# A change to a kernel

A Trainium2 kernel in Tile for eight cores. Each change is traced through the code before it is run; then its result is given, and at the end why.

## The inputs

From the reference program:

~~~python
kernel_name = 'mk_decoder_postln_d1_seqx_r8_0bb897'
~~~

The reference program's inputs, by name, type and shape, before any split over the cores:

~~~text
x: bfloat16 [8, 256, 128]
ctx_1024: bfloat16 [8, 1601, 128]
L0_attn_Wq: bfloat16 [128, 128]
L0_attn_Wk: bfloat16 [128, 128]
L0_attn_Wv: bfloat16 [128, 128]
L0_attn_Wp: bfloat16 [128, 128]
L0_attn_pos_emb_k: bfloat16 [256, 8]
L0_xattn_Wq: bfloat16 [128, 128]
L0_xattn_Wk: bfloat16 [128, 128]
L0_xattn_Wv: bfloat16 [128, 128]
L0_xattn_Wo: bfloat16 [128, 128]
L0_ffn_Wr: bfloat16 [128, 8]
L0_ffn_W1: bfloat16 [8, 128, 512]
L0_ffn_W2: bfloat16 [8, 512, 128]
~~~

## The kernel

This version passes the check below.

~~~python
from concourse import mybir
import concourse.bass as bass
from concourse.libnrt import PhysicalAddress, get_dma_mask_from_physical, logical_to_physical_core_id
BF = mybir.dt.bfloat16
F32 = mybir.dt.float32
F16 = mybir.dt.float16
U32 = mybir.dt.uint32
AF = mybir.ActivationFunctionType
OP = mybir.AluOpType
AX = mybir.AxisListType
PSUM = bass.MemoryType.PSUM
END = object()
GROUP = [list(range(8))]
C = 128
NCH = 2
NB = C // 16
NKT = 13
PREP = (1, 1, 2, 0, 1, 0, 1, 0, 1, 0, 1, 0, 0, 0, 0, 1, 1, 1, 1)
NEXT = (0, 0, 0, 0, 0, 0, 0, 0, 0, 0, 1, 0, 1, 1, 1, 1, 1, 1, 1, 1, 1, 1)
EARLY = 3
SC = 1.0 / (8.0 ** 0.5)
_DBG = False
def input_shard_spec():
    s = ("core_a", "core_b", "hbm")
    return {"x": (s, None, None), "ctx_1024": (s, None, None)}
def kernel(tc, ins, outs):
    nc = tc.nc
    with tc.tile_pool(name="cp", bufs=1) as cp, tc.tile_pool(
        name="wp", bufs=2
    ) as wp, tc.tile_pool(
        name="big", bufs=3, space=PSUM
    ) as pbig, tc.tile_pool(name="ms", bufs=1, space=PSUM) as pms, tc.tile_pool(
        name="ac", bufs=1, space=PSUM
    ) as pac:
        with tc.manual_schedule(engines={mybir.EngineType.PE}):
            _body(tc, nc, ins, outs, cp, wp, pbig, pms, pac)
def _body(tc, nc, ins, outs, cp, wp, pbig, pms, pac):
    V, S, G, T = nc.vector, nc.scalar, nc.gpsimd, nc.tensor
    def dump(name, ap):
        if _DBG:
            d = nc.dram_tensor("dbg_" + name, list(ap.shape), ap.dtype)
            nc.sync.dma_start(out=d[:], in_=ap)
    def load(eng, n, src, shape):
        t = cp.tile(shape, BF, name=n)
        eng.dma_start(out=t[:], in_=src)
        return t
    x_tok = load(nc.sync, "x_tok", ins["x"][0].rearrange("(c p) d -> p c d", p=C), [C, NCH, 128])
    wq = load(nc.scalar, "wq", ins["L0_attn_Wq"][:, :], [128, 128])
    wk = load(nc.sync, "wk", ins["L0_attn_Wk"][:, :], [128, 128])
    posn = load(nc.scalar, "posn", ins["L0_attn_pos_emb_k"].rearrange("(t p) d -> p t d", p=128), [128, 2, 8])
    wv = load(nc.sync, "wv", ins["L0_attn_Wv"][:, :], [128, 128])
    ctx = cp.tile([128, NKT, 128], BF, name="ctx")
    cin = ins["ctx_1024"][0]
    nc.sync.dma_start(out=ctx[:, 0:12, :], in_=cin[0:1536, :].rearrange("(p k) d -> p k d", p=128))
    xk = load(nc.scalar, "xk", ins["L0_xattn_Wk"][:, :], [128, 128])
    nc.sync.dma_start(out=ctx[0:65, 12, :], in_=cin[1536:1601, :])
    xv = load(nc.sync, "xv", ins["L0_xattn_Wv"][:, :], [128, 128])
    wr = load(nc.sync, "wr", ins["L0_ffn_Wr"][:, :], [128, 8])
    warm = cp.tile([128, 512], BF, name="warm")
    V.memset(warm[:], 0.0)
    tab = cp.tile([1, 8], F32, name="tab")
    S.activation(tab[:], warm[0:1, 0:8], AF.Exp)
    pwm = pac.tile([128, 512], F32, name="pwm", tag="acc")
    def spin(n):
        for _ in range(n):
            T.matmul(pwm[:], warm[:, 0:128], warm[:], start=True, stop=True)
    idb = cp.tile([128, 128], BF, name="idb")
    idf = cp.tile([128, 128], F32, name="idf")
    idh = cp.tile([128, 128], F16, name="idh")
    G.memset(idf[:], 1.0)
    G.affine_select(out=idf[:], in_=idf[:], pattern=[[-1, 128]], compare_op=OP.is_equal, fill=0.0, base=0, channel_multiplier=1)
    V.tensor_copy(idb[:], idf[:])
    r4 = cp.tile([8, 4, 32], BF, name="r4")
    G.memset(r4[:], 1.0)
    G.affine_select(out=r4[:], in_=r4[:], pattern=[[-8, 4], [1, 32]], compare_op=OP.is_equal, fill=0.0, base=0, channel_multiplier=-1)
    mj = cp.tile([128, 16], F32, name="mj")
    G.memset(mj[:], SC)
    G.affine_select(out=mj[:], in_=mj[:], pattern=[[8, 16]], compare_op=OP.is_ge, fill=0.0, base=-120, channel_multiplier=1)
    G.affine_select(out=mj[:], in_=mj[:], pattern=[[-8, 16]], compare_op=OP.is_ge, fill=0.0, base=127, channel_multiplier=-1)
    m16 = cp.tile([128, 16], F32, name="m16")
    G.memset(m16[:], 1.0)
    G.affine_select(out=m16[:], in_=m16[:], pattern=[[-8, 16]], compare_op=OP.is_ge, fill=0.0, base=0, channel_multiplier=1)
    G.affine_select(out=m16[:], in_=m16[:], pattern=[[8, 16]], compare_op=OP.is_ge, fill=0.0, base=7, channel_multiplier=-1)
    mh = cp.tile([128, 8, 16], BF, name="mh")
    V.tensor_tensor(out=mh[:], in0=m16[:, 0:8].unsqueeze(2).broadcast_to([128, 8, 16]), in1=m16[:, 8:16].unsqueeze(2).broadcast_to([128, 8, 16]), op=OP.add)
    WqS = cp.tile([128, 4, 4, 8, 4], BF, name="WqS")
    xq = load(nc.gpsimd, "xq", ins["L0_xattn_Wq"][:, :], [128, 128])
    wp_ = load(nc.gpsimd, "wp_", ins["L0_attn_Wp"][:, :], [128, 128])
    xo = load(nc.gpsimd, "xo", ins["L0_xattn_Wo"][:, :], [128, 128])
    vs = cp.tile([128, 2, 16, 32], BF, name="vs")
    G.memset(vs[:], 0.0)
    G.memset(vs[:, :, :, 16:17], 1.0)
    v2 = cp.tile([128, NKT, 16, 32], BF, name="v2")
    G.memset(v2[:, 0:5], 0.0)
    G.memset(WqS[:], 0.0)
    G.memset(v2[:, 5:NKT], 0.0)
    G.memset(v2[:, :, :, 16:17], 1.0)
    epsc = cp.tile([C, 1], F32, name="epsc")
    G.memset(epsc[:], -0.5)
    spin(4)
    xT = cp.tile([128, 256], BF, name="xT")
    px = pms.tile([128, 256], BF, name="px", tag="ms")
    for c in range(NCH):
        T.transpose(px[:, c * C:(c + 1) * C], x_tok[:, c, :], idb[:])
    V.tensor_copy(xT[:], px[:])
    pw = pbig.tile([128, 3, 128], BF, name="pw", tag="big")
    T.transpose(pw[:, 0, :], wq[:], idb[:])
    WqT = cp.tile([128, 128], BF, name="WqT")
    V.tensor_copy(WqT[:], pw[:, 0, :])
    wqR = cp.tile([128, 16, 16, 8], BF, name="wqR")
    for g in range(2):
        V.tensor_copy(wqR[:, g * 8:g * 8 + 8], WqT[:, g * 64:g * 64 + 64].rearrange("p (h d) -> p h d", d=8).unsqueeze(2).broadcast_to([128, 8, 16, 8]))
    eT = cp.tile([8, 512], BF, name="eT")
    ptx = cp.tile([128, 496], BF, name="ptx")
    kh = cp.tile([128, 256], BF, name="kh")
    kl = cp.tile([128, 256], BF, name="kl")
    WkT = cp.tile([128, 128], BF, name="WkT")
    WvT = cp.tile([128, 128], BF, name="WvT")
    V.tensor_copy(idh[:], idf[:])
    def prefix():
        T.transpose(pw[:, 1, :], wk[:], idb[:])
        S.copy(WkT[:], pw[:, 1, :])
        pet = pac.tile([8, 256], BF, name="pet", tag="acc")
        for t in range(2):
            T.transpose(pet[:, t * 128:(t + 1) * 128], posn[:, t, :], idb[:])
        for o, n, i0 in ((127, 128, 128), (255, 128, 0), (0, 127, -128), (383, 128, -127)):
            src = pet[:, i0:i0 + n] if i0 >= 0 else pet[:, -i0:1 - i0].broadcast_to([8, n])
            S.activation(eT[:, o:o + n], src, AF.Copy, scale=2.0)
        pk = pms.tile([128, 256], F32, name="pk", tag="ms")
        T.matmul(pk[:], WkT[:], xT[:], start=True, stop=True)
        S.copy(kh[:], pk[:])
        V.tensor_tensor(out=kl[:], in0=pk[:], in1=kh[:], op=OP.subtract)
        yield
        pp = pac.tile([128, 496], F32, name="pp", tag="acc")
        for k in range(4):
            for g in range(4):
                jr = 4 * g + k
                T.matmul(pp[32 * g:32 * g + 32, :], r4[:, k, :], eT[:, jr:jr + 496], start=(k == 0), stop=(k == 3), skip_group_check=True, tile_position=(0, 32 * g))
        S.copy(ptx[:], pp[:])
        yield
    def late_consts():
        negm = cp.tile([128, 1], F32, name="negm")
        V.tensor_reduce(out=negm[:], in_=idf[:, 1:128:4], axis=AX.X, op=OP.add, negate=True)
        tri = cp.tile([C, C], BF, name="tri")
        G.memset(tri[:], 1.0)
        G.affine_select(out=tri[:], in_=tri[:], pattern=[[1, C]], compare_op=OP.is_ge, fill=0.0, base=0, channel_multiplier=-1)
        ones = cp.tile([C, C], BF, name="ones")
        G.memset(ones[:], 1.0)
        iot = cp.tile([C, 8], F32, name="iot")
        G.iota(iot[:], pattern=[[1, 8]], base=0, channel_multiplier=0, allow_small_or_imprecise_dtypes=True)
        rlt = cp.tile([8, 8, 8], F32, name="rlt")
        G.memset(rlt[:], 1.0)
        G.affine_select(out=rlt[:], in_=rlt[:], pattern=[[1, 8], [-1, 8]], compare_op=OP.is_gt, fill=0.0, base=0, channel_multiplier=0)
        pid = G.partition_id()
        before = cp.tile([8, 8], F32, name="before")
        G.tensor_copy(before[:], rlt[:].rearrange("a p r -> a (p r)")[:, bass.ds(pid * 8, 8)])
        return negm, tri, ones, iot, before
    negm, tri, ones, iot, before = late_consts()
    WF = cp.tile([128, 2, 128], F32, name="WF")
    wrF = cp.tile([128, 8], F32, name="wrF")
    ctxT = cp.tile([128, NKT * 128], BF, name="ctxT")
    NK = 1536 + 65
    kS = cp.tile([128, 4, NK], BF, name="kS")
    onek = cp.tile([32, NK], BF, name="onek")
    G.memset(onek[:], 1.0)
    kT = [cp.tile([128, 1024], BF, name="kTa"), cp.tile([128, NK - 1024], BF, name="kTb")]
    XkT = cp.tile([128, 128], BF, name="XkT")
    XvT = cp.tile([128, 128], BF, name="XvT")
    XqT = cp.tile([128, 128], BF, name="XqT")
    km = cp.tile([128, 4], F32, name="km")
    w12 = []
    def prep():
        pw = pac.tile([128, 6, 128], BF, name="pw2", tag="acc")
        T.transpose(pw[:, 0, :], xk[:], idb[:])
        T.transpose(pw[:, 1, :], xv[:], idb[:])
        T.transpose(pw[:, 5, :], wv[:], idb[:])
        S.copy(XkT[:], pw[:, 0, :])
        pc = pbig.tile([128, 1024], BF, name="pc", tag="big")
        for kt in range(8):
            T.transpose(pc[:, kt * 128:kt * 128 + 128], ctx[:, kt, :], idb[:])
        S.copy(ctxT[:, 0:1024], pc[:])
        yield
        pc = pms.tile([128, NK - 1024], BF, name="pc1", tag="ms")
        for kt in range(8, NKT):
            m = 128 if kt < 12 else 65
            T.transpose(pc[:, (kt % 8) * 128:(kt % 8) * 128 + m], ctx[0:m, kt, :], idb[0:m, 0:m])
        S.copy(ctxT[:, 1024:NK], pc[:])
        S.copy(XvT[:], pw[:, 1, :])
        S.copy(WvT[:], pw[:, 5, :])
        yield
        for half in range(2):
            o, n = (0, 1024) if half == 0 else (1024, NK - 1024)
            pq = pbig.tile([128, 1024], F32, name="pq", tag="big")
            for a in range(0, n, 512):
                b = min(n, a + 512)
                T.matmul(pq[:, a:b], XkT[:], ctxT[:, o + a:o + b], start=True, stop=True)
            S.copy(kT[half][:], pq[:, 0:n])
            for c in range(4):
                for t in range(2):
                    (nc.sync if t else nc.gpsimd).dma_start(out=kS[t:128:4, c, o:o + n], in_=kT[half][32 * c:32 * c + 32, :])
            yield
        for t in range(2, 4):
            nc.sync.dma_start(out=kS[t:128:4, :, :], in_=onek[:].unsqueeze(1).broadcast_to([32, 4, NK]))
        w12.append(load(nc.sync, "w1", ins["L0_ffn_W1"].rearrange("e d f -> d e f"), [128, 8, 512]))
        w12.append(load(nc.sync, "w2", ins["L0_ffn_W2"].rearrange("e (t f) d -> f e t d", f=128), [128, 8, 4, 128]))
        pv = pms.tile([128, 2, 128], F32, name="pv", tag="ms")
        for t in range(2):
            T.matmul(pv[:, t, :], xT[:, t * 128:(t + 1) * 128], WvT[:], start=True, stop=True)
        pvr = pv[:].rearrange("p t (h d) -> p t h d", d=8)
        V.tensor_copy(vs[:, :, :, 0:8], pvr)
        V.tensor_tensor(out=vs[:, :, :, 8:16], in0=pvr, in1=vs[:, :, :, 0:8], op=OP.subtract)
        yield
        T.transpose(pw[:, 2, :], xq[:], idb[:])
        T.transpose(pw[:, 3, :], wp_[:], idb[:])
        T.transpose(pw[:, 4, :], xo[:], idb[:])
        for u in range(2):
            S.copy(WqS[:, :, :, :, u], pw[:, 2, :].rearrange("p (c r d) -> p c r d", c=4, d=8))
        S.copy(XqT[:], pw[:, 2, :])
        S.copy(WF[:], pw[:, 3:5, :])
        G.tensor_copy(wrF[:], wr[:])
        yield
        for k0 in range(0, NKT, 4):
            nk = min(4, NKT - k0)
            m = 128 if nk == 4 else 65
            pq = pac.tile([128, 4, 128], F32, name="pqv", tag="acc")
            for k in range(nk):
                T.matmul(pq[0:m, k, :], ctxT[:, (k0 + k) * 128:(k0 + k) * 128 + m], XvT[:], start=True, stop=True)
            part = (kT[0][:, 0:512], kT[0][:, 512:1024], kT[1][:], km[:, 0:3])[k0 // 4]
            V.tensor_reduce(out=km[:, k0 // 4:k0 // 4 + 1], in_=part, axis=AX.X, op=OP.max, apply_absolute_value=True)
            S.copy(v2[0:m, k0:k0 + nk, :, 0:8], pq[0:m, 0:nk, :].rearrange("p k (h d) -> p k h d", d=8))
            yield
    unsafe = [cp.tile([1, 1], mybir.dt.int32, name=f"unsafe_{i}") for i in range(NCH)]
    accs = [None] * NCH
    crossing = []
    x1 = [cp.tile([C, 128], F32, name=f"x1_{i}") for i in range(NCH)]
    qS = [cp.tile([128, 4, C], BF, name=f"qS_{i}") for i in range(NCH)]
    x2 = [cp.tile([C, 128], F32, name=f"x2_{i}") for i in range(NCH)]
    oh = cp.tile([C, NCH, 8], BF, name="oh")
    ohf = cp.tile([C, NCH, 8], F32, name="ohf")
    x22 = [cp.tile([C, 128], F32, name=f"x22_{i}") for i in range(NCH)]
    ohT = cp.tile([8, NCH, C], F32, name="ohT")
    lim = cp.tile([C, NCH], F32, name="lim")
    fo = [cp.tile([C, 128], F32, name=f"fo_{i}") for i in range(NCH)]
    call = cp.tile([8, 8, 1], F32, name="call")
    land = cp.tile([C, NCH, 8, 128], BF, name="land")
    mine = [cp.tile([C, 128], BF, name=f"mine_{i}") for i in range(NCH)]
    G.memset(land[:], 0.0)
    def layernorm(dst, src):
        st = wp.tile([C, 6], F32, name="bnst")
        mv = wp.tile([C, 2], F32, name="bnmv")
        rs = wp.tile([C, 1], F32, name="bnrs")
        V.bn_stats(out=st[:], in_=src)
        V.bn_aggr(out=mv[:], in_=st[:])
        V.tensor_scalar(out=rs[:], in0=mv[:, 1:2], scalar1=1e-5, scalar2=None, op0=OP.add)
        G.tensor_tensor(out=rs[:], in0=rs[:], in1=epsc[:], op=OP.pow)
        V.tensor_scalar(out=dst, in0=src, scalar1=mv[:, 0:1], scalar2=rs[:], op0=OP.subtract, op1=OP.mult)
    def attn_out(pa, k, res, dst, sp=0):
        ac = wp.tile([128, 4, C], F32, name=f"ac{k}")
        V.tensor_copy(ac[:], pa[:])
        hot(2 * sp)
        yield
        pt = pms.tile([C, 4, 128], F32, name="pd", tag="ms")
        for c in range(4):
            T.transpose(pt[:, c, :], ac[:, c, :], idf[:])
        hot(2 * sp)
        pv = pt[:].rearrange("p c (r i) -> p c r i", i=32)
        rd = wp.tile([C, 4, 4], F32, name=f"rd{k}")
        V.reciprocal(out=rd[:], in_=pv[:, :, :, 16])
        rb = rd[:].unsqueeze(3).broadcast_to([C, 4, 4, 8])
        y = wp.tile([C, 4, 4, 8], F32, name=f"y{k}")
        if k == 0:
            V.tensor_reduce(out=y[:], in_=pv[:, :, :, 0:16].rearrange("p c r (u d) -> p c r d u", u=2), axis=AX.X, op=OP.add)
            V.tensor_tensor(out=y[:], in0=y[:], in1=rb, op=OP.mult)
        else:
            V.tensor_tensor(out=y[:], in0=pv[:, :, :, 0:8], in1=rb, op=OP.mult)
        yield
        pyt = pms.tile([128, C], F32, name="pyt", tag="ms")
        T.transpose(pyt[:], y[:].rearrange("p c r d -> p (c r d)"), idf[:])
        yT = wp.tile([128, C], F32, name=f"yT{k}")
        V.tensor_copy(yT[:], pyt[:])
        hot(sp)
        yield
        pr = pms.tile([C, 128], F32, name="pr", tag="ms")
        T.matmul(pr[:], yT[:], WF[:, k, :], start=True, stop=True)
        hot(5 * sp)
        xr = wp.tile([C, 128], F32, name=f"xr{k}")
        V.tensor_tensor(out=xr[:], in0=pr[:], in1=res, op=OP.add)
        layernorm(dst, xr[:])
    def self_chunk(i):
        cs = slice(i * C, (i + 1) * C)
        HB = NB // 2
        qb = [wp.tile([128, HB, 16, 16], F16, name=f"qb{z}") for z in range(2)]
        qm = [wp.tile([128, 2, HB, 8, 16], BF, name=f"qm{z}") for z in range(2)]
        pq = pms.tile([128, C], F32, name="pqs", tag="ms")
        T.matmul(pq[:], WqT[:], xT[:, cs], start=True, stop=True)
        qh = wp.tile([128, C], BF, name="qh")
        ql = wp.tile([128, C], BF, name="ql")
        V.tensor_scalar(out=qh[:], in0=pq[:], scalar1=SC, scalar2=None, op0=OP.mult)
        V.scalar_tensor_tensor(out=ql[:], in0=pq[:], scalar=SC, in1=qh[:], op0=OP.mult, op1=OP.subtract)
        def mask_q(z):
            for u, q in enumerate((qh, ql)):
                (G if i else V).tensor_tensor(
                    out=qm[z][:, u],
                    in0=q[:, z * 64:z * 64 + 64].rearrange("p (b j) -> p b j", j=16).unsqueeze(2).broadcast_to([128, HB, 8, 16]),
                    in1=mh[:].unsqueeze(1).broadcast_to([128, HB, 8, 16]),
                    op=OP.mult,
                )
        def mask_qb(z, h0, n, src):
            V.tensor_tensor(
                out=qb[z][:, :, h0:h0 + n, :].rearrange("p b h j -> p h b j"),
                in0=src[:, :, z * 64:z * 64 + 64].rearrange("p h (b j) -> p h b j", j=16),
                in1=mj[:].unsqueeze(1).unsqueeze(1).broadcast_to([128, n, HB, 16]),
                op=OP.mult,
            )
        mask_q(0)
        yield
        for g in range(2):
            pqb = pbig.tile([128, 8, C], F32, name="pqb", tag="big")
            for h in range(8):
                T.matmul(pqb[:, h, :], wqR[:, g * 8 + h].rearrange("p j d -> p (j d)"), xT[:, cs], start=True, stop=True)
            for z in range(2):
                mask_qb(z, g * 8, 8, pqb)
            yield
        mask_q(1)
        et = wp.tile([128, 2, 16, C], F16, name="et")
        def flip(u, e):
            pt = (pms if i == 0 or crossing else pbig).tile([128, 2, 2, 2, 128], F16, name="pt", tag="ms" if i == 0 or crossing else "big")
            for t in range(2):
                for b2 in range(2):
                    for hh in range(2):
                        T.transpose(pt[:, t, b2, hh, :], e[:, hh, b2, t * 128:(t + 1) * 128], idh[:])
            ev = et[:].rearrange("p t h (b j) -> p t b h j", j=16)
            for t in range(2):
                V.tensor_copy(ev[:, t, u * 2:u * 2 + 2], pt[:, t].rearrange("p b g (h j) -> p b (g h) j", j=16))
        prev = None
        for u in range(NB // 2):
            pbt = pbig.tile([128, 2, 2, 256], F32, name="pb0", tag="big")
            pb = [pbt[:, 0], pbt[:, 1]]
            for b2 in range(2):
                b = u * 2 + b2
                s0 = i * C + b * 16
                for hh in range(2):
                    T.matmul(pb[hh][:, b2, :], qb[b // HB][:, b % HB, hh * 8:hh * 8 + 8, :].rearrange("p h j -> p (h j)"), ptx[:, 240 - s0:496 - s0], start=(b2 == 0), stop=False, skip_group_check=True)
            yield
            for b2 in range(2):
                b = u * 2 + b2
                for k, (qi, kk) in enumerate(((0, kh), (1, kh), (0, kl))):
                    for hh in range(2):
                        p = slice(hh * 64, hh * 64 + 64)
                        T.matmul(pb[hh][:, b2, :], qm[b // HB][p, qi, b % HB].rearrange("p h j -> p (h j)"), kk[p, :], start=False, stop=(k == 2), skip_group_check=True)
            e = wp.tile([128, 2, 2, 256], F16, name="e")
            mx = [wp.tile([128, 2], F32, name=f"mx{hh}") for hh in range(2)]
            for hh in range(2):
                V.tensor_reduce(out=mx[hh][:], in_=pb[hh], axis=AX.X, op=OP.max, negate=True)
            for hh in range(2):
                for b2 in range(2):
                    S.activation(e[:, hh, b2, :], pb[hh][:, b2, :], AF.Exp, bias=mx[hh][:, b2:b2 + 1])
            yield
            if prev is not None:
                flip(*prev)
                yield
            prev = (u, e)
        flip(*prev)
        yield
        pa = pms.tile([128, 4, C], F32, name="pa", tag="ms")
        for t in range(2):
            for c in range(4):
                for r in range(4):
                    h = 4 * c + r
                    T.matmul(pa[32 * r:32 * r + 32, c, :], vs[:, t, h, :], et[:, t, h, :], start=(t == 0 and c == 0), stop=(t == 1), skip_group_check=True, tile_position=(0, 32 * r))
        yield
        yield from attn_out(pa, 0, x_tok[:, i, :], x1[i][:])
        yield
        px1 = pms.tile([128, C], F32, name="px1", tag="ms")
        T.transpose(px1[:], x1[i][:], idf[0:C, 0:C])
        x1T = wp.tile([128, 2, C], BF, name="x1T")
        V.tensor_copy(x1T[:, 0], px1[:])
        V.tensor_tensor(out=x1T[:, 1], in0=px1[:], in1=x1T[:, 0], op=OP.subtract)
        yield
        pqp = pac.tile([128, C], F32, name="pqp", tag="acc") if i == 0 else pms.tile([128, C], F32, name="pqp", tag="ms")
        T.matmul(pqp[:], XqT[:], x1T[:, 0], start=True, stop=True)
        qk = wp.tile([128, 1], F32, name="qk")
        V.tensor_reduce(out=qk[:], in_=pqp[:], axis=AX.X, op=OP.max, apply_absolute_value=True)
        V.tensor_tensor(out=qk[:], in0=qk[:], in1=km[:, 3:4], op=OP.mult)
        pq2 = pms.tile([128, 4, C], F32, name="pq2", tag="ms")
        for c in range(4):
            for u in range(2):
                T.matmul(pq2[:, c, :], WqS[:, c].rearrange("p r d t -> p (r d t)"), x1T[:, u], start=(u == 0), stop=(u == 1))
        q2h = wp.tile([128, 4, C], BF, name="q2h")
        V.tensor_copy(q2h[:], pq2[:])
        V.scalar_tensor_tensor(out=qS[i][:], in0=q2h[:], scalar=negm[:], in1=pq2[:], op0=OP.mult, op1=OP.add)
        pb = (pac if i == 0 else pms).tile([1, 16], F32, name="pbd", tag="acc" if i == 0 else "ms")
        T.matmul(pb[:], qk[:], m16[:], start=True, stop=True)
        bm = wp.tile([1, 1], F32, name="bm")
        V.tensor_reduce(out=bm[:], in_=pb[:], axis=AX.X, op=OP.max)
        V.tensor_scalar(out=unsafe[i][:], in0=bm[:], scalar1=60.0 / SC, scalar2=None, op0=OP.is_gt)
        yield
    def guard(i):
        val = nc.values_load(unsafe[i][0:1, 0:1], engines=(mybir.EngineType.PE, mybir.EngineType.DVE), min_val=0, max_val=1)
        with tc.If(val > 0, preferred_fallthrough_block=False):
            mxs = wp.tile([C, 16, 2], F32, name="mxs")
            for c in range(4):
                for r in range(4):
                    for half, (o, n) in enumerate(((0, 1024), (1024, NK - 1024))):
                        p = pbig.tile([C, 1024], F32, name="pmx", tag="big")
                        for a in range(0, n, 512):
                            b = min(n, a + 512)
                            T.matmul(p[:, a:b], qS[i][32 * r:32 * r + 32, c, :], kS[32 * r:32 * r + 32, c, o + a:o + b], start=True, stop=True)
                        V.tensor_reduce(out=mxs[:, 4 * c + r, half:half + 1], in_=p[:, 0:n], axis=AX.X, op=OP.max)
            Mx = wp.tile([C, 16, 32], F32, name="Mx")
            V.memset(Mx[:], 0.0)
            V.tensor_reduce(out=Mx[:, :, 2], in_=mxs[:], axis=AX.X, op=OP.max, negate=True)
            pm = pbig.tile([128, 4, C], F32, name="pmt", tag="big")
            for c in range(4):
                T.transpose(pm[:, c, :], Mx[:, 4 * c:4 * c + 4, :].rearrange("p r i -> p (r i)"), idf[:])
            V.tensor_tensor(out=qS[i][:], in0=qS[i][:], in1=pm[:], op=OP.add)
    def cross():
        def av(i, kt, es):
            if kt == 0:
                accs[i] = pac.tile([128, 4, C], F32, name="pa2", tag="acc")
            pa = accs[i]
            m = 128 if kt < 12 else 65
            for c in range(4):
                for r in range(4):
                    T.matmul(pa[32 * r:32 * r + 32, c, :], v2[0:m, kt, 4 * c + r, :], es[r // 2][0:m, r % 2, c, :],
                             start=(kt == 0 and c == 0), stop=(kt == NKT - 1), skip_group_check=True, tile_position=(0, 32 * r))
        prev = None
        for i in range(NCH):
            guard(i)
            for kt in range(NKT):
                m = 128 if kt < 12 else 65
                pbs = [pbig.tile([128, 2, 4, C], F32, name="pbx", tag="big") for _ in range(2)]
                for c in range(4):
                    for r in range(4):
                        T.matmul(pbs[r // 2][0:m, r % 2, c, :], kS[32 * r:32 * r + 32, c, kt * 128:kt * 128 + m], qS[i][32 * r:32 * r + 32, c, :],
                                 start=True, stop=True, skip_group_check=True)
                es = []
                for rp in range(2):
                    e = wp.tile([128, 2, 4, C], BF, name="ex", bufs=5)
                    S.activation(e[0:m], pbs[rp][0:m], AF.Exp, scale=SC)
                    es.append(e)
                yield
                if prev is not None:
                    av(*prev)
                    if prev[1] == NKT - 1:
                        yield prev[0]
                prev = (i, kt, es)
                yield
        av(*prev)
    def post_chunk(i, sp=0):
        yield from attn_out(accs[i], 1, x1[i][:], x2[i][:], sp)
        dump(f"x2_{i}", x2[i][:])
        yield
        px2 = pms.tile([128, C], F32, name="px2", tag="ms")
        T.transpose(px2[:], x2[i][:], idf[:])
        x2T = wp.tile([128, C], F32, name="x2T")
        x2b = wp.tile([128, C], BF, name="x2b")
        V.tensor_copy(x2b[:], px2[:])
        V.tensor_copy(x2T[:], px2[:])
        G.tensor_scalar(out=x22[i][:], in0=x2[i][:], scalar1=2.0, scalar2=None, op0=OP.mult)
        hot(sp)
        yield
        pl = pms.tile([C, 8], F32, name="pl", tag="ms")
        T.matmul(pl[:], x2T[:], wrF[:], start=True, stop=True)
        lg = wp.tile([C, 8], F32, name="lg")
        V.tensor_copy(lg[:], pl[:])
        m8 = wp.tile([C, 8], F32, name="m8")
        ix = wp.tile([C, 8], U32, name="ix")
        V.max(out=m8[:], in_=lg[:])
        V.max_index(out=ix[:], in_max=m8[:], in_values=lg[:])
        ixf = wp.tile([C, 1], F32, name="ixf")
        V.tensor_copy(ixf[:], ix[:, 0:1])
        V.tensor_scalar(out=oh[:, i], in0=iot[:], scalar1=ixf[:], scalar2=None, op0=OP.is_equal)
        nm = wp.tile([C, 1], F32, name="nm")
        V.tensor_scalar(out=nm[:], in0=m8[:, 0:1], scalar1=-1.0, scalar2=None, op0=OP.mult)
        ee = wp.tile([C, 8], F32, name="ee")
        S.activation(ee[:], lg[:], AF.Exp, bias=nm[:])
        sm = wp.tile([C, 1], F32, name="sm")
        V.tensor_reduce(out=sm[:], in_=ee[:], axis=AX.X, op=OP.add)
        V.reciprocal(out=sm[:], in_=sm[:])
        V.tensor_copy(ohf[:, i], oh[:, i])
        ohp = wp.tile([C, 8], F32, name="ohp")
        V.tensor_scalar(out=ohp[:], in0=oh[:, i], scalar1=sm[:], scalar2=None, op0=OP.mult)
        yield
        yield x2b, ohp
    def positions(i):
        ppp = pms.tile([C, 8], F32, name="ppp", tag="ms")
        T.matmul(ppp[:], tri[:], oh[:, i], start=True, stop=(i == 0))
        for j in range(i):
            T.matmul(ppp[:], ones[:], oh[:, j], start=False, stop=(j == i - 1))
        ps = wp.tile([C, 8], F32, name="ps")
        V.tensor_tensor(out=ps[:], in0=ppp[:], in1=ohf[:, i], op=OP.mult)
        V.tensor_reduce(out=lim[:, i:i + 1], in_=ps[:], axis=AX.X, op=OP.add)
        V.tensor_scalar(out=lim[:, i:i + 1], in0=lim[:, i:i + 1], scalar1=-1.0, scalar2=320.5, op0=OP.mult, op1=OP.add)
        poT = pms.tile([8, C], F32, name="poT", tag="ms")
        T.transpose(poT[:], ohf[:, i], idf[:])
        V.tensor_copy(ohT[:, i], poT[:])
    def ffn1(ph, e, x2b):
        for f in range(4):
            T.matmul(ph[:, f, :], w12[0][:, e, f * 128:(f + 1) * 128], x2b[:], start=True, stop=True)
    def ffn2(po, e, hs):
        for f in range(4):
            T.matmul(po[:], hs[:, f, :], w12[1][:, e, f, :], start=(f == 0), stop=(f == 3))
    def relu(eng, hs, ph):
        if eng is S:
            S.activation(hs[:], ph[:], AF.Relu)
        else:
            V.tensor_scalar(out=hs[:], in0=ph[:], scalar1=0.0, scalar2=None, op0=OP.max)
    def axpy(dst, po, scalar, add, minus=False):
        V.scalar_tensor_tensor(out=dst, in0=po, scalar=scalar, in1=add, op0=OP.mult, op1=OP.subtract if minus else OP.add)
    late = []
    def early_post(i):
        for r in post_chunk(i):
            if r is None:
                yield
        x2b, ohp = r
        late.append(r)
        yield
        positions(i)
        yield
        for e in range(EARLY):
            ph = pms.tile([128, 4, C], F32, name="ph", tag="ms")
            ffn1(ph, e, x2b)
            hs = wp.tile([128, 4, C], BF, name="hs")
            relu(V, hs, ph)
            yield
            yield
            po = pms.tile([C, 128], F32, name="po", tag="ms")
            ffn2(po, e, hs)
            axpy(fo[i][:], po[:], ohp[:, e:e + 1], fo[i][:] if e else x2[i][:], e == 0)
            yield
            yield
    def filler(i):
        x2b, ohp = late[0]
        q = []
        def f2():
            e, hs = q.pop(0)
            po = pbig.tile([C, 128], F32, name="pof", tag="big")
            ffn2(po, e, hs)
            tmp = wp.tile([C, 128], F32, name="tmp")
            S.activation(tmp[:], po[:], AF.Copy, scale=ohp[:, e:e + 1])
            G.tensor_tensor(out=fo[i][:], in0=fo[i][:], in1=tmp[:], op=OP.add)
        for e in range(EARLY, 8):
            ph = pbig.tile([128, 4, C], F32, name="phf", tag="big")
            ffn1(ph, e, x2b)
            hs = wp.tile([128, 4, C], BF, name="hsf", bufs=4)
            relu(S, hs, ph)
            q.append((e, hs))
            yield
            if len(q) == 3:
                f2()
                yield
        while q:
            f2()
            yield
    fill = []
    def hot(n):
        for _ in range(n):
            next(fill[0], None)
    def chain(*gens):
        for g in gens:
            yield from g
    def drain(g):
        for _ in g:
            pass
    side = chain(prefix(), prep())
    selfs = chain(*[self_chunk(i) for i in range(1, NCH)])
    for n, _ in enumerate(self_chunk(0)):
        for g, plan in ((side, PREP), (selfs, NEXT)):
            for _ in range(plan[n] if n < len(plan) else 0):
                next(g, None)
    drain(side)
    crossing.append(True)
    others = [selfs]
    for tag in cross():
        if tag is not None:
            others.append(early_post(tag))
        for g in others:
            next(g, None)
    for g in others:
        drain(g)
    out = outs[0]
    with tc.collective(replica_groups=GROUP, shared_outs=[call[:], land[:]], sems=1 + NCH) as cc:
        keep = [None, None]
        def counts():
            pcn = pac.tile([8, 1], F32, name="pcn", tag="acc")
            for i in range(NCH):
                T.matmul(pcn[:], oh[:, i], ones[:, 0:1], start=(i == 0), stop=(i == NCH - 1))
            cnt = cp.tile([8, 1], F32, name="cnt")
            V.tensor_copy(cnt[:], pcn[:])
            inc = cc.remote_dma_broadcast_einops(call[:], cnt[:], remote_sem=cc.sems[0], repeat="R p f -> S p R f")
            cc.wait_inc(cc.sems[0], inc, acquire=[call[:]])
            cm = cp.tile([8, 8], F32, name="cm")
            V.tensor_tensor(out=cm[:], in0=call[:].rearrange("p r f -> p (r f)"), in1=before[:], op=OP.mult)
            base = cp.tile([8, 1], F32, name="base")
            V.tensor_reduce(out=base[:], in_=cm[:], axis=AX.X, op=OP.add)
            return base
        def kept(base):
            pbs = pbig.tile([C, NCH], F32, name="pbs", tag="big")
            for i in range(NCH):
                T.matmul(pbs[:, i:i + 1], ohT[:, i], base[:], start=True, stop=True)
            kp = cp.tile([C, NCH], F32, name="kp")
            V.tensor_tensor(out=kp[:], in0=pbs[:], in1=lim[:], op=OP.is_lt)
            return kp
        def finish(i):
            layernorm(mine[i][:], fo[i][:])
            for arm in tc.SwitchCoreId([mybir.EngineType.Pool]):
                rank = arm.logical % 8
                node0 = arm.logical - rank
                dst = [logical_to_physical_core_id(node0 + r) for r in range(8)]
                if rank == 0:
                    total = 0
                    for r in range(1, 8):
                        total += bin(get_dma_mask_from_physical(dst[r], dst[0])).count("1")
                    cc.wait_inc(cc.sems[1 + i], total, acquire=[land[:, i]])
                else:
                    pa = PhysicalAddress.from_phys(dst[0], node_id=arm.node_id_4)
                    cc.remote_dma(land[:, i, rank, :], mine[i][:], remote_sem=cc.sems[1 + i], pid=pa.pnc, routing_id=pa.rid,
                                  dma_engine_mask=get_dma_mask_from_physical(arm.pa.phys, dst[0]))
            nc.sync.dma_start(out=out[1:8, i * C:(i + 1) * C, :].rearrange("r p d -> p r d"), in_=land[:, i, 1:8, :])
            nc.scalar.dma_start(out=out[0, i * C:(i + 1) * C, :], in_=mine[i][:])
        last = NCH - 1
        fill.append(filler(0))
        for r in post_chunk(last, True):
            pass
        drain(fill[0])
        x2b, ohp = r
        q = []
        base = None
        def f2():
            e, hs = q.pop(0)
            po = (pac if e % 2 else pms).tile([C, 128], F32, name="pot", tag="acc" if e % 2 else "ms")
            ffn2(po, e, hs)
            axpy(fo[last][:], po[:], ohp[:, e:e + 1], fo[last][:] if e else x2[last][:], e == 0)
        for e in range(10):
            if e < 8:
                ph = pbig.tile([128, 4, C], F32, name="pht", tag="big")
                ffn1(ph, e, x2b)
                hs = wp.tile([128, 4, C], BF, name="hst", bufs=4)
                relu(V if e in (3, 5) else S, hs, ph)
                q.append((e, hs))
            if e == 1:
                base = counts()
                positions(last)
            if e > 1:
                f2()
            if e == 7:
                kp = kept(base)
                for i in range(NCH):
                    axpy(fo[i][:], fo[i][:], kp[:, i:i + 1], x22[i][:])
                V.tensor_scalar(out=ohp[:], in0=ohp[:], scalar1=kp[:, last:NCH], scalar2=None, op0=OP.mult)
                finish(0)
        finish(last)
~~~

## The check

Each version is built for the chip and then run in the instruction-level simulator with its race detector on. The run must end, and the outputs must be finite and agree with the reference within bounds. A version can fail by a data race, a semaphore race, a deadlock, NaN or inf, wrong values, a read of memory that it has not written, or a refusal by the build. The simulator fills memory that was never written with NaN and refuses most reads of bytes that still belong to an earlier tile. Tile gives a tile its slot at its first write; tiles of one tag take their slots in the order in which the code first writes them, while other ready work may be reordered; a deadlock over slots is found when the kernel is built.

## Change 1, to the kernel above

~~~diff
--- before.py
+++ after.py
@@ -15,8 +15,8 @@
 NCH = 2
 NB = C // 16
 NKT = 13
-PREP = (1, 1, 2, 0, 1, 0, 1, 0, 1, 0, 1, 0, 0, 0, 0, 1, 1, 1, 1)
-NEXT = (0, 0, 0, 0, 0, 0, 0, 0, 0, 0, 1, 0, 1, 1, 1, 1, 1, 1, 1, 1, 1, 1)
+PREP = (1, 1, 2, 0, 1, 0, 1, 0, 1, 0, 1, 0, 0, 0, 0, 0, 1, 0, 0, 3)
+NEXT = (0, 0, 0, 0, 0, 0, 0, 0, 0, 0, 1, 0, 1, 1, 1, 1, 1, 1, 1, 1, 0, 0)
 EARLY = 3
 SC = 1.0 / (8.0 ** 0.5)
 _DBG = False
@@ -222,11 +222,12 @@
         for k0 in range(0, NKT, 4):
             nk = min(4, NKT - k0)
             m = 128 if nk == 4 else 65
-            pq = pac.tile([128, 4, 128], F32, name="pqv", tag="acc")
+            pq = pbig.tile([128, 4, 128], F32, name="pqv", tag="big")
             for k in range(nk):
                 T.matmul(pq[0:m, k, :], ctxT[:, (k0 + k) * 128:(k0 + k) * 128 + m], XvT[:], start=True, stop=True)
-            part = (kT[0][:, 0:512], kT[0][:, 512:1024], kT[1][:], km[:, 0:3])[k0 // 4]
-            V.tensor_reduce(out=km[:, k0 // 4:k0 // 4 + 1], in_=part, axis=AX.X, op=OP.max, apply_absolute_value=True)
+            if k0 == 0:
+                for j, part in enumerate((kT[0][:, 0:512], kT[0][:, 512:1024], kT[1][:], km[:, 0:3])):
+                    V.tensor_reduce(out=km[:, j:j + 1], in_=part, axis=AX.X, op=OP.max, apply_absolute_value=True)
             S.copy(v2[0:m, k0:k0 + nk, :, 0:8], pq[0:m, 0:nk, :].rearrange("p k (h d) -> p k h d", d=8))
             yield
     unsafe = [cp.tile([1, 1], mybir.dt.int32, name=f"unsafe_{i}") for i in range(NCH)]
@@ -362,6 +363,8 @@
             prev = (u, e)
         flip(*prev)
         yield
+        if crossing:
+            yield
         pa = pms.tile([128, 4, C], F32, name="pa", tag="ms")
         for t in range(2):
             for c in range(4):
@@ -369,14 +372,21 @@
                     h = 4 * c + r
                     T.matmul(pa[32 * r:32 * r + 32, c, :], vs[:, t, h, :], et[:, t, h, :], start=(t == 0 and c == 0), stop=(t == 1), skip_group_check=True, tile_position=(0, 32 * r))
         yield
-        yield from attn_out(pa, 0, x_tok[:, i, :], x1[i][:])
-        yield
+        for _ in attn_out(pa, 0, x_tok[:, i, :], x1[i][:]):
+            yield
+            if crossing:
+                yield
+        yield
+        if crossing:
+            yield
         px1 = pms.tile([128, C], F32, name="px1", tag="ms")
         T.transpose(px1[:], x1[i][:], idf[0:C, 0:C])
         x1T = wp.tile([128, 2, C], BF, name="x1T")
         V.tensor_copy(x1T[:, 0], px1[:])
         V.tensor_tensor(out=x1T[:, 1], in0=px1[:], in1=x1T[:, 0], op=OP.subtract)
         yield
+        if crossing:
+            yield
         pqp = pac.tile([128, C], F32, name="pqp", tag="acc") if i == 0 else pms.tile([128, C], F32, name="pqp", tag="ms")
         T.matmul(pqp[:], XqT[:], x1T[:, 0], start=True, stop=True)
         qk = wp.tile([128, 1], F32, name="qk")
@@ -398,19 +408,18 @@
     def guard(i):
         val = nc.values_load(unsafe[i][0:1, 0:1], engines=(mybir.EngineType.PE, mybir.EngineType.DVE), min_val=0, max_val=1)
         with tc.If(val > 0, preferred_fallthrough_block=False):
-            mxs = wp.tile([C, 16, 2], F32, name="mxs")
+            mxs = wp.tile([C, 16, 4], F32, name="mxs")
             for c in range(4):
                 for r in range(4):
-                    for half, (o, n) in enumerate(((0, 1024), (1024, NK - 1024))):
-                        p = pbig.tile([C, 1024], F32, name="pmx", tag="big")
-                        for a in range(0, n, 512):
-                            b = min(n, a + 512)
-                            T.matmul(p[:, a:b], qS[i][32 * r:32 * r + 32, c, :], kS[32 * r:32 * r + 32, c, o + a:o + b], start=True, stop=True)
-                        V.tensor_reduce(out=mxs[:, 4 * c + r, half:half + 1], in_=p[:, 0:n], axis=AX.X, op=OP.max)
+                    for j in range(4):
+                        n = min(512, NK - 512 * j)
+                        p = pms.tile([C, 512], F32, name="pmx", tag="ms")
+                        T.matmul(p[:, 0:n], qS[i][32 * r:32 * r + 32, c, :], kS[32 * r:32 * r + 32, c, 512 * j:512 * j + n], start=True, stop=True)
+                        V.tensor_reduce(out=mxs[:, 4 * c + r, j:j + 1], in_=p[:, 0:n], axis=AX.X, op=OP.max)
             Mx = wp.tile([C, 16, 32], F32, name="Mx")
             V.memset(Mx[:], 0.0)
             V.tensor_reduce(out=Mx[:, :, 2], in_=mxs[:], axis=AX.X, op=OP.max, negate=True)
-            pm = pbig.tile([128, 4, C], F32, name="pmt", tag="big")
+            pm = pms.tile([128, 4, C], F32, name="pmt", tag="ms")
             for c in range(4):
                 T.transpose(pm[:, c, :], Mx[:, 4 * c:4 * c + 4, :].rearrange("p r i -> p (r i)"), idf[:])
             V.tensor_tensor(out=qS[i][:], in0=qS[i][:], in1=pm[:], op=OP.add)
@@ -512,6 +521,7 @@
     def early_post(i):
         for r in post_chunk(i):
             if r is None:
+                yield
                 yield
         x2b, ohp = r
         late.append(r)
~~~

### Trace

1. The hunks, in order.
 - Hunk 1: `PREP` and `NEXT`, the trips on which `side` and `selfs` advance.
 - Hunk 2: `pqv` moves from `pac` tag "acc" to `pbig` tag "big"; the four `km` reductions all run at `k0 == 0`.
 - Hunk 3: an extra yield before `pa` when `crossing`.
 - Hunk 4: doubled yields around `attn_out`, `px1` and `pqp`.
 - Hunk 5: in `guard`, `mxs` becomes [C,16,4]; `pmx` becomes [C,512] in "ms"; `pmt` moves to "ms".
 - Hunk 6: a second yield per `None` in `early_post`.

2. `PREP` totals. `side` has 2 yields in `prefix`, then 2 (`pc`, `pc1`), 2 halves, 1 (`vs`), 1 (`WqS`) and 4 `pqv` trips, so 12. Old sum: 12. New sum: 1+1+2+1+1+1+1+1+3 = 12. Entries 0 to 14 are unchanged, so `vs` is still built at n=8 and `WqS`, `WF`, `XqT` at n=10. `k0=0` now runs at n=16, and `k0=4,8,12` at n=19. Only the tail of `prep` is left to `drain(side)`.

3. Yields of `self_chunk(0)`: n=0; 1 and 2 (`pqb`); u0 3,4; u1 5,6,7; u2 8,9,10; u3 11,12,13; last flip 14; `pa` 15; `attn_out` 16,17,18; then 19, 20 (`px1`), 21. `crossing` is empty throughout, so no extra yield occurs. Index 19 of `PREP` is reached.

4. Is `km[:, 3:4]` written before `V.tensor_tensor(out=qk[:], in0=qk[:], in1=km[:, 3:4], op=OP.mult)`? That line runs between n=20 and n=21; the `km` writes come at n=16. The j=3 reduction reads `km[:, 0:3]`, written by j=0 to 2 just before. `kT[0]` and `kT[1]` were filled at n=4 and n=6. Every column has its writer first.

5. Is `v2` complete before `av` reads it? All four `S.copy(v2[0:m, ...])` precede `cross()`. For k0=12, m=65, and `av` reads `v2[0:65, 12]`. It is complete.

6. `NEXT` now gives 1 at n=10 and one at each of n=12 to 19: nine advances of `self_chunk(1)`. They reach y0 (n=10), y1 and y2 (`pqb`), y3 (u0 bias), y4 (u0 exp), y5 (u1 bias), y6 (u1 exp), y7 (flip u0, in "big"), y8 (u2 bias, n=19). So when `cross()` starts, the u=2 `pbt` is open with only its bias matmuls done.

7. Can "big" (3 slots) run out? At n=16 `pqv` is written and copied out before the next `pbt`. At n=19 three `pqv` tiles pass one after another, while `selfs` stands after its flip with no open big tile; then `pbt` u2 opens. `cross` kt=0 takes two `pbs` slots beside it: 1+2=3. Both are freed by their Exps, whose operands do not depend on `pbt`. The next resume finishes `pbt`. At y11, u3 opens and kt's two tiles again make 3. A serial order with at most three live tiles exists, and PE follows program order, so no cycle forms.

8. Does the open accumulation in `pbt` survive `guard(0)`? The guard's matmuls with `start=True` write the "ms" bank. The Trainium skill's PSUM page says `first_mm` clears bits in its own 2 KiB bank only. The following `pbs` tiles use other slots, hence other banks. The sum stays intact.

9. PSUM space: "big" 3×4 KiB is six banks, "ms" one, "acc" one, eight in all. `pqv` is 2 KiB within a 4 KiB slot; `pmx` is 512×4 = 2048 bytes; `pmt` is 4×128×4 = 2048. All fit. `mxs` grows by 128 bytes per buffer.

10. "acc" order after removing `pqv`: `pw2` (last read at n=10), `pqp` and `pbd` at n=20 to 21, then `pa2`. Each predecessor has its last read earlier in the code. That pool closes.

11. Does anything hold "ms" at a guard? At `guard(0)` the last "ms" tile is chunk 0's `pq2`, consumed by `qS[0]` on V. For `guard(1)`, count the remaining yields of chunk 1: y9, y10 (flip u1), y11, y12, y13 (flip u2), y14 (flip u3), y15 extra, y16 (`pa`), y17 to y22 (three doubled), y23, y24, y25 (`px1`), y26, y27. From y8 that is 19 advances. `cross` yields 2×13 = 26 times for i=0 before `guard(1)`. So `qS[1]` and `unsafe[1]` are written in time, and "ms" is free; `early_post(0)` starts only after `av(0,12)`, past that guard.

12. Are the guard's values covered? j=0..3 gives n = 512, 512, 512, 1601−1536 = 65, and the reduction takes exactly `p[:, 0:n]`. All four columns of all 16 heads are written before `in_=mxs[:]` is reduced to [C,16], matching `Mx[:, :, 2]`. Each `pmx` waits for the prior reduction because "ms" has one slot, so two row tiles r and r+1 never write the bank together, the case the skill's PSUM page warns of. Engines in the block remain PE and DVE, matching `values_load`.

13. Doubled yields in `attn_out`: could `pa` be overwritten meanwhile? `pa` is copied to `ac` in the next resume, and chunk 1 is the sole "ms" user until then. The final part of `attn_out` (`pr`, `layernorm`) runs when the `for` loop exhausts it, before `px1` reads `x1[1]`. The order of writer and reader is kept.

14. `early_post`: six `None`s now cost 12 yields, then 1+1+12, 26 in all. From the tag onward `cross` gives 1+1+24 = 26 advances, and `drain` takes the rest. On the first advance `ac1` is copied from `accs[0]`, before `av(1,0)` writes the next `pa2`. The tuple still reaches `r` without a yield, and `late[0]` exists before `filler(0)`.

15. Weighing: the riskiest new access is the u=2 `pbt` left open across the guard and the first `pbs` pair. It is closed by the exact count of three slots and by `pmx` living in "ms". The other strong candidate, chunk 1 finishing after `guard(1)`, closes at 19 against 26. No fault was found; the forecast is a pass.

Verdict before the run: it passes the check (chance of passing: 90 in 100).

### Result

The version passed the check.

## Why change 1 passed

A near version deadlocked:

~~~text
concourse.bass_interp.DeadlockException: Deadlock detected!
Tile pmx_757 (needed by I-755, BassTileConditionalBlock from kernel.py::410) is waiting for a slot of tag 'big' of pool 'big' (bufs=3); only 1 of that tag's slots is held (by pb0_712), but this control-flow block can't start until as many are free as its body uses.
If the tiles on a line above must be live at the same time, raise bufs= for their tag or give some of them another tag.
Core 0, ins I-896, InstMatmult from kernel.py::445 deadlocked waiting for instruction I-893, InstTensorTensor from kernel.py::426 to complete in instruction I-896
[cut]
~~~

From that version to this one:

~~~diff
--- before.py
+++ after.py
@@ -409,17 +409,16 @@
         val = nc.values_load(unsafe[i][0:1, 0:1], engines=(mybir.EngineType.PE, mybir.EngineType.DVE), min_val=0, max_val=1)
         with tc.If(val > 0, preferred_fallthrough_block=False):
-            mxs = wp.tile([C, 16, 2], F32, name="mxs")
+            mxs = wp.tile([C, 16, 4], F32, name="mxs")
             for c in range(4):
                 for r in range(4):
-                    for half, (o, n) in enumerate(((0, 1024), (1024, NK - 1024))):
-                        p = pbig.tile([C, 1024], F32, name="pmx", tag="big")
-                        for a in range(0, n, 512):
-                            b = min(n, a + 512)
-                            T.matmul(p[:, a:b], qS[i][32 * r:32 * r + 32, c, :], kS[32 * r:32 * r + 32, c, o + a:o + b], start=True, stop=True)
-                        V.tensor_reduce(out=mxs[:, 4 * c + r, half:half + 1], in_=p[:, 0:n], axis=AX.X, op=OP.max)
+                    for j in range(4):
+                        n = min(512, NK - 512 * j)
+                        p = pms.tile([C, 512], F32, name="pmx", tag="ms")
+                        T.matmul(p[:, 0:n], qS[i][32 * r:32 * r + 32, c, :], kS[32 * r:32 * r + 32, c, 512 * j:512 * j + n], start=True, stop=True)
+                        V.tensor_reduce(out=mxs[:, 4 * c + r, j:j + 1], in_=p[:, 0:n], axis=AX.X, op=OP.max)
             Mx = wp.tile([C, 16, 32], F32, name="Mx")
             V.memset(Mx[:], 0.0)
             V.tensor_reduce(out=Mx[:, :, 2], in_=mxs[:], axis=AX.X, op=OP.max, negate=True)
-            pm = pbig.tile([128, 4, C], F32, name="pmt", tag="big")
+            pm = pms.tile([128, 4, C], F32, name="pmt", tag="ms")
             for c in range(4):
                 T.transpose(pm[:, c, :], Mx[:, 4 * c:4 * c + 4, :].rearrange("p r i -> p (r i)"), idf[:])
~~~

The version could most easily have broken at `guard(0)`. With the new `NEXT`, chunk 1 stands just after the u=2 bias matmuls when `cross()` begins, so one `pbt` (name "pb0", tag "big") is open with its sum unfinished while `guard` emits its conditional block.

The near version kept `pmx` and `pmt` in "big". Its message states the deciding rule: the block "can't start until as many are free as its body uses". The tag has 3 slots and only one was held, by `pb0_712`, yet the block could not start, so its body, with its many `pmx` tiles, asks for all 3. That tile is released only by its Exp activations, which need the `kh` and `kl` matmuls. `PE` is under `manual_schedule`, so those matmuls stand behind the block in program order. Each waited for the other.

`p = pms.tile([C, 512], F32, name="pmx", tag="ms")` and the same move of `pmt` take the block's demand off "big". It now needs the single "ms" slot. At `guard(0)` the last "ms" tile is chunk 0's `pq2`, whose readers are already issued; at `guard(1)` chunk 1 has ended (19 advances needed, 26 made) and `early_post(0)` has not begun. `km` also stays safe: all four columns are written at n=16, before `qk` reads column 3.

The trace in hindsight. The forecast was right. Steps 8 and 11 decided it: "ms" holds the guard's tiles and is free at both guards, while `pbt` stays open in "big". Recounts agree: `PREP` sums to 12 old and new, `NEXT` gives nine advances, and chunk 1 needs 19 of the 26 before `guard(1)`. The trace named the open `pbt` as the riskiest spot, but not the rule that the block can't start until as many slots are free as its body uses; step 7's "three live tiles" count took in `pqv`, `pbt` and `pbs` and left the block out. The run settles that the slots suffice; bank behaviour on a chip is not run.

To carry over. When a schedule change leaves a tile open across a `tc.If`, check whether the block's body takes slots of that tile's tag: the message shows the block waits for all of them before it starts.
